# A change to a kernel

A Trainium2 kernel in raw Bass for eight cores. Each change is traced through the code before it is run; then its result is given, and at the end why.

## The inputs

From the reference program:

~~~python
kernel_name = 'mk_xattn_ffn_d2_seqx_r8_0dd54a'
~~~

The reference program's inputs, by name, type and shape, before any split over the cores:

~~~text
x: float32 [8, 256, 256]
ctx_2048: float32 [8, 64, 256]
L0_xattn_ln_w: float32 [256]
L0_xattn_ln_b: float32 [256]
L0_xattn_wq: float32 [2048, 256]
L0_xattn_wq_scale: float32 []
L0_xattn_q_in_scale: float32 [256]
L0_xattn_wqx: float32 [2048, 256]
L0_xattn_wqx_scale: float32 []
L0_xattn_qx_in_scale: float32 [256]
L0_xattn_wk: float32 [1024, 256]
L0_xattn_wk_scale: float32 []
L0_xattn_k_in_scale: float32 [256]
L0_xattn_wv: float32 [1024, 256]
L0_xattn_wv_scale: float32 []
L0_xattn_v_in_scale: float32 [256]
L0_xattn_w_kv_x: float32 [2048, 256]
L0_xattn_qln_w: float32 [128]
L0_xattn_qln_b: float32 [128]
L0_xattn_kln_w: float32 [128]
L0_xattn_kln_b: float32 [128]
L0_xattn_qxln_w: float32 [128]
L0_xattn_qxln_b: float32 [128]
L0_xattn_kxln_w: float32 [128]
L0_xattn_kxln_b: float32 [128]
L0_xattn_wproj: float32 [256, 4096]
L0_xattn_proj_w_scale: float32 []
L0_xattn_proj_in_scale: float32 []
L0_xattn_proj_smooth: float32 [4096]
L0_ffn_expert_bias: float32 [8]
L0_ffn_gate_w: float32 [8, 256]
L0_ffn_w1: float32 [8, 128, 256]
L0_ffn_w2: float32 [8, 256, 128]
L0_ffn_w3: float32 [8, 128, 256]
L0_ffn_sw1: float32 [128, 256]
L0_ffn_sw2: float32 [256, 128]
L0_ffn_sw3: float32 [128, 256]
L1_xattn_wq: float32 [256, 256]
L1_xattn_bq: float32 [256]
L1_xattn_wkv: float32 [512, 256]
L1_xattn_bkv: float32 [512]
L1_xattn_wp: float32 [256, 256]
L1_xattn_bp: float32 [256]
L1_ffn_select_weight: float32 [8, 256, 8]
L1_ffn_select_mean_diff: float32 [8, 256]
L1_ffn_imp_center: float32 [8]
L1_ffn_imp_slope: float32 [8]
L1_ffn_lora_update: float32 [8, 256, 8]
L1_ffn_lora_degen: float32 [8, 256, 8]
L1_ffn_bias_w: float32 [8, 256]
L1_ffn_debias_w: float32 [8, 256]
~~~

## The kernel

This version passes the check below. Parts that the changes do not touch are left out, as marked.

~~~python
import concourse.bass as bass
from concourse import mybir
from contextlib import ExitStack
import numpy as np
F32 = mybir.dt.float32
F32R = mybir.dt.float32r
BF16 = mybir.dt.bfloat16
F16 = mybir.dt.float16
U16 = mybir.dt.uint16
U32 = mybir.dt.uint32
ALU = mybir.AluOpType
ACT = mybir.ActivationFunctionType
AX = mybir.AxisListType
CORES = 8
B, S, SC, D, HD = 1, 256, 64, 256, 128
G, NH = 8, 16
KT = D // 128
TT = S // 128
# ... lines 19 to 21 left out
HEAD_SCALE = 1.0 / float(np.sqrt(HD))
Q_IN, QX_IN, K_IN, V_IN = range(4)
# ... lines 24 to 29 left out
        self.engine, self.semaphore, self.count = engine, semaphore, 0
    def tick(self, instruction):
        self.count += 1
        return instruction.then_inc(self.semaphore, 1)
    def settle(self):
        self.engine.wait_ge(self.semaphore, self.count)
# ... lines 36 to 38 left out
def keep_busy(nc, bank, ident, products):
    for _ in range(products):
        nc.tensor.matmul(bank[:, 0:128], ident[:], ident[:], start=True, stop=True)
def spread(column, shape):
    return column.unsqueeze(2).to_broadcast(shape)
class Programs:
    def __init__(self, sync, gpsimd, scalar, vector, tensor):
        self.sync, self.gpsimd, self.scalar, self.vector, self.tensor = sync, gpsimd, scalar, vector, tensor
def attention_layer0(nc, sem, sb, early_sb, ps, P, work, w_q, xs_parts, x, ctxT, x1, x1_ready, ident, minus_half,
                     kT_done, q_done, qT_ready):
    PROJECTED_LATER, CAT_SLOTS = 3, 4
    STEPS = range(-2, NH + PROJECTED_LATER)
    KINDS = (K_IN, Q_IN, QX_IN, V_IN)
    K_BANKS, CK_BANK, V_BANK, CV_BANKS = ((2, 3), (6, 7)), 4, 5, (5, 4)
    CHUNK = 512
    HALF_G = CHUNK // HD
    w_out = sb("w_out", [128, 2 * NH, D], BF16)
    params = sb("params", [128, PARAMS])
    vin = params[:, 0:KT * 6].rearrange("p (t n) -> p t n", t=KT)
# ... lines 58 to 60 left out
    in_scale = sb("in_scale", [128, 4, KT])
    in_affine = sb("in_affine", [128, 4, KT, 2])
# ... lines 63 to 68 left out
    xs_hi, xs_lo = xs_parts[:, 0], xs_parts[:, 1]
    k_rstd = sb("k_rstd", [128, 2, TT, HALF_G])
    k_shift = sb("k_shift", [128, 2, HALF_G])
    kx_var = sb("kx_var", [2 * SC, HALF_G])
    kx_rstd = sb("kx_rstd", [2 * SC, HALF_G])
    kx_shift = sb("kx_shift", [2 * SC, HALF_G])
    kxT = sb("kxT", [128, HALF_G, 2, SC])
    vx = sb("vx", [2 * SC, NG])
    q_stats = sb("q_stats", [128, TT, 4, 3])
# ... lines 78 to 84 left out
    pT = sb("pT", [128, 2, TT, S])
    pxT = sb("pxT", [TT * SC, 2, S])
    y = sb("y", [128, 2, 2 * S], BF16)
    clipped = sb("clipped", [128, 2, 2 * S], F16)
    cat = sb("cat", [128, CAT_SLOTS, 2, S], F16)
    kT, v, qT = (work[:, i * G * S:(i + 1) * G * S] for i in range(3))
    q_work = work[:, 3 * G * S:3 * G * S + 3 * TT * 4 * HD].rearrange("p (a t n) -> p a t n", a=3, t=TT)
    q_raw, q_norm = q_work[:, 0:2], q_work[:, 2]
    kT = kT.rearrange("p (g s) -> p g s", g=G)
# ... lines 94 to 98 left out
    y_in = early_sb("y_in", [128, 4, KT * S], BF16)
    clipped_in = early_sb("clipped_in", [128, 2, KT * S], F16)
    xq = early_sb("xq", [128, 2, KT, S], F16)
    k_stats = early_sb("k_stats", [128, 2, TT, HALF_G, 3])
    k_var = early_sb("k_var", [128, 2, TT, HALF_G])
    k_norm = early_sb("k_norm", [128, TT, NG])
    kx_stats = early_sb("kx_stats", [2 * SC, HALF_G, 3])
    kx_norm = early_sb("kx_norm", [2 * SC, CHUNK])
    ps_q, ps_s = ps[:, 0:2], ps[:, 2:4]
    ps_pxT = ps[:, 4, 0:128]
# ... lines 109 to 115 stand in the diff
    (params_in, ctx_in, w_kx_in, w_vx_in, w_k0_in, w_k1_in, w_v0_in, w_v1_in, w_out_in, x_in, consts_ready,
     scales_ready, exp_warmed, blocks_zeroed) = semaphores(
        "params_in ctx_in w_kx_in w_vx_in w_k0_in w_k1_in w_v0_in w_v1_in w_out_in x_in consts_ready scales_ready "
        "exp_warmed blocks_zeroed")
    w_q_in = [sem(f"a0_w_q{g}_in") for g in range(G)]
    (x_var_ready, x_rstd_ready, z_ready, zT_done, affine_ready, y_in_ready, xq_ready, xs_hi_ready,
     xs_ready) = semaphores("x_var_ready x_rstd_ready z_ready zT_done affine_ready y_in_ready xq_ready xs_hi_ready "
                            "xs_ready")
# ... lines 124 to 131 stand in the diff
    (scores_done, top_ready, exp_ready, p_ready, pT_done, pT_ready, pv_done, y_ready, cat_ready,
     out_done) = semaphores("scores_done top_ready exp_ready p_ready pT_done pT_ready pv_done y_ready cat_ready out_done")
    dve_order, pool_order = semaphores("dve_order pool_order")
    def head(i):
        return 0 <= i < NH
    def scored(step):
        return {-2: 0, -1: -1}.get(step, step + 1)
    def group_at(step, ahead):
        g, odd = divmod(step + ahead, 2)
        return g if not odd and 0 <= g < G else None
    def raws_done(g):
        return TT * g
    def sync(sp):
        sp.dma_start(x[:], P["x"][0].rearrange("(p t) d -> p t d", p=128)).then_inc(x_in, 16)
        sp.dma_start(params[:], P["params"]).then_inc(params_in, 16)
        sp.dma_start(ctxT[:].rearrange("p t a s -> p (t a s)"), P["ctxT"]).then_inc(ctx_in, 16)
        for which, loaded in enumerate((w_kx_in, w_vx_in)):
            for half in range(2):
                sp.dma_start(w_kvx[:, which, half].rearrange("p t n -> p (t n)"), P["w_kvx"][which, half]
                             ).then_inc(loaded, 16)
    def gpsimd(pool, beside):
        pool_ticks = Ticks(pool, pool_order)
        tick, settle = pool_ticks.tick, pool_ticks.settle
        def keys_or_values_in(which, half, loaded):
            nc.gpsimd.dma_start(w_kv[:, which, half].rearrange("p t n -> p (t n)"), P["w_kv"][which, half]
                                ).then_inc(loaded, 16)
        def queries_in(g):
            nc.gpsimd.dma_start(w_q[:, g].rearrange("p t n -> p (t n)"), P["w_q"][g]).then_inc(w_q_in[g], 16)
        def output_in():
            nc.gpsimd.dma_start(w_out[:].rearrange("p c n -> p (c n)"), P["w_out"]).then_inc(w_out_in, 16)
        def power(var, out, var_ready, value, ready):
            pool.wait_ge(var_ready, value)
            rows, columns = out.shape
            nc.gpsimd.tensor_tensor(out, var, minus_half[0:rows, 0:columns], ALU.pow).then_inc(ready, 1)
# ... lines 166 to 172 left out
        def queries_normalised(g):
            pool.wait_ge(q_shift_ready, g + 1)
            wait(pool, qT_done, 2 * g)
            for j in range(4):
                cols = slice(j * HD, (j + 1) * HD)
# ... lines 178 to 180 left out
        nc.gpsimd.memset(minus_half[:], -0.5).then_inc(consts_ready, 1)
# ... lines 182 to 184 left out
        nc.gpsimd.affine_select(out=ident[:], in_=ident[:], compare_op=ALU.not_equal, fill=1.0, base=0,
# ... lines 186 to 189 left out
        power(mv[:, :, 1], rstd[:], x_var_ready, 1, x_rstd_ready)
# ... lines 191 to 198 left out
        power(kx_var[:], kx_rstd[:], kx_var_ready, 1, kx_rstd_ready)
        keys_power(1)
        for g in range(4, G):
            queries_in(g)
        for n in STEPS:
            if (g := group_at(n, 4)) is not None:
                queries_power(g)
            if (g := group_at(n, 4)) is not None:
                queries_normalised(g)
# ... lines 208 to 231 stand in the diff
                                 ).then_inc(vx_ready, 1)
        def keys_normalised(half):
            act.wait_ge(k_shift_ready, half + 1)
            for j in range(HALF_G):
                at = half * CHUNK + j * HD
                last = nc.scalar.activation(k_norm[:, 0, at:at + HD], ps[:, K_BANKS[half][0], j * HD:(j + 1) * HD],
                                            ACT.Identity, scale=k_rstd[:, half, 0, j:j + 1],
                                            bias=k_shift[:, half, j:j + 1])
            last.then_inc(k_norm0_ready, 1)
        def keys_out(half):
            act.wait_ge(kT_done, 2 * half + 1)
            first = half * HALF_G
            nc.scalar.activation(kT[:, first:first + 2].rearrange("p g s -> p (g s)"), ps[:, K_BANKS[half][0]],
                                 ACT.Identity, scale=vec[:, 2:3], bias=vec[:, 3:4]).then_inc(kT0_ready, 1)
        def values_out(half):
            act.wait_ge(v_done, 2 * half + 1)
            nc.scalar.activation(v[:, 0, half * CHUNK:(half + 1) * CHUNK], ps[:, V_BANK], ACT.Copy
                                 ).then_inc(v0_ready, 1)
        def first_queries_normalised():
            act.wait_ge(q_shift_ready, 1)
            for j in range(4):
                cols = slice(j * HD, (j + 1) * HD)
                last = nc.scalar.activation(q_norm[:, 0, cols], ps_q[:, 0, cols], ACT.Identity,
                                            scale=q_rstd[:, 0, j:j + 1], bias=q_shift[:, j:j + 1])
            last.then_inc(q_norm0_ready, 1)
        def first_queries_out():
            act.wait_ge(qT_done, 1)
            nc.scalar.activation(qT[:, 0, 0, :], ps_q[:, 0, :], ACT.Identity, scale=q_affine[:, 0, 0:1],
                                 bias=q_affine[:, 0, 1:2]).then_inc(qT_ready, 1)
        def queries_raw(g):
            for t in range(TT):
                act.wait_ge(q_done, TT * g + t + 1)
                wait(act, (q_norm0_ready, q_norm1_ready)[t], g - 1)
                nc.scalar.activation(q_raw[:, g % 2, t, :], ps_q[:, t, :], ACT.Copy).then_inc(q_raw_ready, 1)
        def queries_out(g):
            for kind in range(2):
                act.wait_ge(qT_done, 2 * g + kind + 1)
                wait(act, scores_done, TT * (2 * g - 2))
                nc.scalar.activation(qT[:, g % 2, kind, :], ps_q[:, kind, :], ACT.Identity,
                                     scale=q_affine[:, kind, 0:1], bias=q_affine[:, kind, 1:2]).then_inc(qT_ready, 1)
        def exponentials(i):
            s = i % 2
            wait(act, pT_done, i - 1)
            for t in range(TT):
# ... lines 276 to 278 left out
                nc.scalar.activation(px[:, s, t], ps_s[:, t, S:S + SC], ACT.Exp, bias=top[:, s, t, 1:2],
                                     accum_out=total[:, s, t, 1:2]).then_inc(exp_ready, 1)
        def probabilities_out(i):
# ... lines 282 to 284 left out
            for t in range(TT):
                keys, rows = slice(t * SC, (t + 1) * SC), slice(t * 128, (t + 1) * 128)
                last = nc.scalar.activation(pxT[keys, i % 2, rows], ps_pxT[keys], ACT.Copy)
            last.then_inc(pT_ready, 1)
        def over_smooth(i):
            act.wait_ge(pv_done, i + 1)
            wait(act, cat_ready, i - 1)
            for part in range(2):
                c = part * NH + i
                last = nc.scalar.activation(y[:, i % 2, part * S:(part + 1) * S], ps_o[i][:, part, :], ACT.Copy,
# ... lines 295 to 297 left out
        nc.scalar.activation(exp_warm[:], minus_half[:, 0:1], ACT.Exp).then_inc(exp_warmed, 1)
        act.wait_ge(affine_ready, 1)
        act.wait_ge(zT_done, 1)
        input_scaled(0)
        input_scaled(1)
        act.wait_ge(scales_ready, 1)
# ... lines 304 to 328 stand in the diff
            if n >= 0 and head(scored(n)):
                exponentials(scored(n))
            if n == 0:
                act.wait_ge(blocks_zeroed, 1)
            if n == NH - 1:
# ... lines 334 to 339 left out
    def vector(dve, beside):
        ticks = Ticks(dve, dve_order)
        tick, settle = ticks.tick, ticks.settle
        def input_parameters():
            for kind in range(4):
                tick(nc.vector.tensor_scalar(inv_in[:, kind, :], vin[:, :, 2 + kind], FP8_SHIFT, None, ALU.mult))
# ... lines 346 to 348 left out
            for i, kind in enumerate(KINDS):
                last = nc.vector.tensor_tensor(in_affine[:, kind], vin[:, :, 0:2],
                                               spread(inv_in[:, kind], [128, KT, 2]), ALU.mult)
            last.then_inc(affine_ready, 1)
        def parameters():
# ... lines 354 to 360 left out
            for kind in range(2):
                tick(nc.vector.tensor_scalar(q_affine[:, kind, :], vec[:, 4 * kind:4 * kind + 2], HEAD_SCALE, None,
                                             ALU.mult))
            settle()
            nc.vector.tensor_copy(in_scale[:, 0, 0:1], in_scale[:, 0, 0:1]).then_inc(scales_ready, 1)
        def statistics(src):
# ... lines 367 to 372 left out
            nc.vector.tensor_scalar(mv[:, :, 1], mv[:, :, 1], 1.0 + EPS, EPS * EPS, ALU.mult, ALU.add
                                    ).then_inc(x_var_ready, 1)
        def normalised():
            dve.wait_ge(x_rstd_ready, 1)
            for t in range(TT):
                last = nc.vector.tensor_scalar(z[:, t, :], x[:, t, :], mv[:, t, 0:1], rstd[:, t:t + 1],
                                               ALU.subtract, ALU.mult)
            last.then_inc(z_ready, 1)
        def fp8_rounded(values, clipped, out):
            tick(nc.vector.tensor_scalar(clipped, values, FP8_TOP, -FP8_TOP, ALU.min, ALU.max))
# ... lines 383 to 388 stand in the diff
            fp8_rounded(y_in[:, i], clipped_in[:, i % 2], xq[:, i % 2].rearrange("p k s -> p (k s)")
# ... lines 390 to 395 stand in the diff
                    in1=xs_hi[:, KINDS[i], kt, :].bitcast(F32), op0=ALU.mult, op1=ALU.subtract)
            last.then_inc(xs_ready, 1)
        def pair_statistics(stats, src):
            tick(nc.vector.bn_stats(stats.rearrange("p a n -> p (a n)"), src.rearrange("p (a f) -> p f a", a=2)))
# ... lines 400 to 410 stand in the diff
            dve.wait_ge(k_rstd_ready, half + 1)
            nc.vector.scalar_tensor_tensor(out=k_shift[:, half], in0=k_stats[:, half, 0, :, 1], scalar=-1.0,
                                           in1=k_rstd[:, half, 0], op0=ALU.mult, op1=ALU.mult
                                           ).then_inc(k_shift_ready, 1)
        def keys_normalised(half):
            for j in range(HALF_G):
                at = half * CHUNK + j * HD
                last = nc.vector.tensor_scalar(k_norm[:, 1, at:at + HD], ps[:, K_BANKS[half][1], j * HD:(j + 1) * HD],
                                               k_stats[:, half, 1, j, 1:2], k_rstd[:, half, 1, j:j + 1], ALU.subtract,
                                               ALU.mult)
            last.then_inc(k_norm1_ready, 1)
        def keys_out(half):
            dve.wait_ge(kT_done, 2 * half + 2)
            first = half * HALF_G + 2
            nc.vector.tensor_scalar(kT[:, first:first + 2].rearrange("p g s -> p (g s)"), ps[:, K_BANKS[half][1]],
                                    vec[:, 2:3], vec[:, 3:4], ALU.mult, ALU.add).then_inc(kT1_ready, 1)
        def values_out(half):
            dve.wait_ge(v_done, 2 * half + 2)
            nc.vector.tensor_copy(v[:, 1, half * CHUNK:(half + 1) * CHUNK], ps[:, V_BANK]).then_inc(v1_ready, 1)
        def context_statistics():
            dve.wait_ge(kx_done, 1)
            for j in range(0, HALF_G, 2):
                pair_statistics(kx_stats[:, j:j + 2], ps_kx[:, j * HD:(j + 2) * HD])
            variances(kx_var[:], kx_stats[:, :, 2], kx_var_ready)
        def context_shifts():
# ... lines 436 to 450 stand in the diff
                last = nc.vector.tensor_scalar(q_norm[:, 1, cols], ps_q[:, 1, cols], q_stats[:, 1, j, 1:2],
                                               q_rstd[:, 1, j:j + 1], ALU.subtract, ALU.mult)
            last.then_inc(q_norm1_ready, 1)
        def first_queries_out():
            dve.wait_ge(qT_done, 2)
            nc.vector.tensor_scalar(qT[:, 0, 1, :], ps_q[:, 1, :], q_affine[:, 1, 0:1], q_affine[:, 1, 1:2], ALU.mult,
                                    ALU.add).then_inc(qT_ready, 1)
        def query_statistics(g):
            for t in range(TT):
                dve.wait_ge(q_raw_ready, raws_done(g - 1) + t + 1)
                wait(dve, q_norm1_ready, g)
                for j in range(0, 4, 2):
                    pair_statistics(q_stats[:, t, j:j + 2], q_raw[:, g % 2, t, j * HD:(j + 2) * HD])
        def query_variances():
            variances(q_var[:], q_stats[:, :, :, 2], q_var_ready)
        def query_shifts(g):
            dve.wait_ge(q_rstd_ready, g + 1)
            wait(dve, q_norm0_ready, g)
            nc.vector.scalar_tensor_tensor(out=q_shift[:], in0=q_stats[:, 0, :, 1], scalar=-1.0, in1=q_rstd[:, 0, :],
                                           op0=ALU.mult, op1=ALU.mult).then_inc(q_shift_ready, 1)
        def queries_normalised(g):
            wait(dve, qT_done, 2 * g)
            for j in range(4):
                cols = slice(j * HD, (j + 1) * HD)
# ... lines 475 to 477 left out
        def tops(i):
            s = i % 2
            for t in range(TT):
                dve.wait_ge(scores_done, TT * i + t + 1)
                nc.vector.tensor_reduce(top[:, s, t, 0:1], ps_s[:, t, 0:S], AX.X, ALU.max, negate=True)
                nc.vector.tensor_reduce(top[:, s, t, 1:2], ps_s[:, t, S:S + SC], AX.X, ALU.max, negate=True
# ... lines 484 to 499 left out
        def result(t):
            dve.wait_ge(out_done, NH)
            nc.vector.scalar_tensor_tensor(out=x1[:, t], in0=ps_out[:, t], scalar=out_scale[:, 0:1], in1=x[:, t],
                                           op0=ALU.mult, op1=ALU.add).then_inc(x1_ready, 1)
        dve.wait_ge(x_in, 16)
        statistics(x)
        dve.wait_ge(params_in, 16)
# ... lines 507 to 546 stand in the diff
                queries_normalised(1)
            if head(n - 2):
                output_rounded(n - 2)
            if (g := group_at(n, 5)) is not None:
                query_statistics(g)
            if n >= 0 and head(scored(n)):
                probabilities(scored(n))
            if (g := group_at(n, 4)) is not None and g != 1:
                query_shifts(g)
                queries_normalised(g)
            beside(n)
        return result
# ... lines 559 to 569 stand in the diff
            rows = slice(t * 128, (t + 1) * 128)
            for kt in range(KT):
                for n, part in enumerate((xs_hi, xs_lo)):
                    last = nc.tensor.matmul(out, part[:, kind, kt, rows], w[:, kt], start=kt + n == 0,
                                            stop=kt + n == KT)
            if done:
                last.then_inc(done, 1)
        def context_keys():
            pe.wait_ge(ctx_in, 16)
            pe.wait_ge(w_kx_in, 32)
            for kt in range(KT):
                for c in range(2):
                    last = nc.tensor.matmul(ps[c * SC:(c + 1) * SC, CK_BANK], ctxT[:, kt, 0],
                                            w_kvx[:, 0, c, kt], start=kt == 0, stop=kt == KT - 1,
# ... lines 584 to 590 stand in the diff
            last.then_inc(kxT_done, 1)
        def context_values(c):
            pe.wait_ge((v1_ready, kxT_ready)[c], (2, 1)[c])
            pe.wait_ge(w_vx_in, 32)
            for kt in range(KT):
                last = nc.tensor.matmul(ps[:, CV_BANKS[c]], ctxT[:, kt].rearrange("p a s -> p (a s)"),
                                        w_kvx[:, 1, c, kt], start=kt == 0, stop=kt == KT - 1)
            last.then_inc(vx_done, 1)
        def keys(half):
            pe.wait_ge((w_k0_in, w_k1_in)[half], 16)
            pe.wait_ge(xs_ready, KINDS.index(K_IN) + 1)
            for t in range(TT):
                linear(ps[:, K_BANKS[half][t]], K_IN, t, w_kv[:, 0, half], k_done)
        def keys_transposed(half):
            pe.wait_ge(k_norm0_ready, half + 1)
            pe.wait_ge(k_norm1_ready, half + 1)
            for i in range(2):
                for gg in range(2):
                    for t in range(TT):
                        g = half * HALF_G + 2 * i + gg
                        last = nc.tensor.transpose(ps[:, K_BANKS[half][i], gg * S + t * 128:gg * S + (t + 1) * 128],
                                                   k_norm[:, t, g * HD:(g + 1) * HD], ident[:])
                last.then_inc(kT_done, 1)
        def values(t, half):
            pe.wait_ge((w_v0_in, w_v1_in)[half], 16)
            pe.wait_ge(xs_ready, KINDS.index(V_IN) + 1)
            if t:
                pe.wait_ge(v0_ready, half + 1)
            elif half:
                pe.wait_ge(v1_ready, half)
            linear(ps[:, V_BANK], V_IN, t, w_kv[:, 1, half], v_done)
        def queries(g):
            pe.wait_ge(w_q_in[g], 16)
            wait(pe, q_raw_ready, raws_done(g - 1))
            wait(pe, qT_ready, 2 if g == 1 else 2 * g - 2)
            places = [(n, t) for t in range(TT) for n in range(2)]
            for n, t in places if g else sorted(places):
                kind, cols = (Q_IN, QX_IN)[n], slice(n * 2 * HD, (n + 1) * 2 * HD)
                pe.wait_ge(xs_ready, KINDS.index(kind) + 1)
                linear(ps_q[:, t, cols], kind, t, w_q[:, g, :, cols], q_done if n else None)
# ... lines 631 to 642 left out
        def scores(i):
            g, s = divmod(i, 2)
            pe.wait_ge(qT_ready, 2 * g + 2)
            if i == 0:
                for ready in (kT0_ready, kT1_ready):
                    pe.wait_ge(ready, 1)
                pe.wait_ge(kxT_ready, 1)
# ... lines 650 to 655 left out
        def probabilities_transposed(i):
            s = i % 2
            wait(pe, pT_ready, i)
            if i == 0:
                pe.wait_ge(vx_ready, 2)
            for t in range(TT):
                pe.wait_ge(p_ready, TT * i + t + 1)
                rows = slice(t * 128, (t + 1) * 128)
                for k in range(TT):
                    nc.tensor.transpose(ps_pT[:, k, rows], p[:, s, t, k * 128:(k + 1) * 128], ident[:])
            nc.tensor.transpose(ps_pxT, px[:, s].rearrange("p t s -> p (t s)"), ident[:]).then_inc(pT_done, 1)
        def values_weighted(i):
            g, s = divmod(i, 2)
            cols = slice(g * HD, (g + 1) * HD)
# ... lines 670 to 672 left out
            if i == 0:
                for ready in (v0_ready, v1_ready, kT0_ready, kT1_ready):
                    pe.wait_ge(ready, 2)
            for k in range(TT):
                nc.tensor.matmul(ps_o[i][:, 0, :], v[:, k, cols], pT[:, s, k, :], start=k == 0, stop=k == TT - 1)
            nc.tensor.matmul(ps_o[i][:, 1, :], vx[:, cols], pxT[:, s, :], start=True, stop=True).then_inc(pv_done, 1)
        def projected(i):
            pe.wait_ge(cat_ready, i + 1)
            if i == 0:
                pe.wait_ge(w_out_in, 16)
            for part in range(2):
                for t in range(TT):
                    last = nc.tensor.matmul(ps_out[:, t, :], cat[:, i % CAT_SLOTS, part, t * 128:(t + 1) * 128],
                                            w_out[:, part * NH + i, :], start=i + part + t == 0,
# ... lines 687 to 711 stand in the diff
                probabilities_transposed(n)
                values_weighted(n - 1)
                values_weighted(n)
            else:
                if head(n - 1) and n < NH:
                    values_weighted(n - 1)
                if head(n):
                    probabilities_transposed(n)
            if head(n - PROJECTED_LATER):
# ... lines 721 to 727 stand in the diff
def row_tile_layers(nc, sem, sb, ps, P, work, w_q, xs_parts, ctx2T, x1, x1_ready, ident, minus_half, freed, freed_at,
                    queries_done, queries_done_at, queries_left, queries_left_at, out, out_stored):
    E, HID = 8, 128
    NE = E + 1
    UNITS = TT * NE
    ORDER = (E, *range(E))
# ... lines 734 to 782 left out
    half = sb("half", [128, TT, NE])
# ... lines 784 to 806 left out
    values = sb("values", [128, D])
# ... lines 808 to 842 left out
    def semaphores(prefix, names):
        return [sem(prefix + name) for name in names.split()]
    (moe_in, a1_in, f1_in, consts_ready, masks_made, w_whole_ready, diag_ready, own_ready, kk_done, kk_ready, vv_done,
     wT_done, wT_ready, scales_done, wp_scale_ready, bq_over_ready, k_blocks_ready, v_blocks_ready,
     late_order) = semaphores(
        "late_", "moe_in a1_in f1_in consts_ready masks_made w_whole_ready diag_ready own_ready kk_done kk_ready vv_done "
        "wT_done wT_ready scales_done wp_scale_ready bq_over_ready k_blocks_ready v_blocks_ready order")
    (m_var_ready, m_rstd_ready, z_ready, zT_done, zT_ready, logits_done, m_exp_ready, chosen_ready, up_high_in,
     up_low_ready, zT_high_ready, zT_low_ready, up_done, th_ready,
     h_ready, hT_done, hT_ready, down_done, x2_ready) = semaphores(
# ... lines 853 to 855 left out
    (a_var_ready, a_rstd_ready, whole_ready, wholeT_done, xT_ready, q_done, qT_ready, scores_done, shifted_ready,
     a_exp_ready, pT_done, pT_ready, o_done, o_whole_ready, oT_done, oqT_ready, out_done, biased_ready,
     x3_ready) = semaphores(
        "a1_", "var_ready rstd_ready whole_ready wholeT_done xT_ready q_done qT_ready scores_done shifted_ready "
        "exp_ready pT_done pT_ready o_done o_whole_ready oT_done oqT_ready out_done biased_ready x3_ready")
    (f_var_ready, f_rstd_ready, rows_ready, rowsT_done, rowsT_ready, zz_ready, dots_done, norm_ready, sq_ready,
     arg_ready, f_exp_ready, f_chosen_ready, cT_done, cT_ready, back_done, twice_ready, result_ready) = semaphores(
# ... lines 863 to 876 left out
    def sync(sp):
# ... lines 878 to 893 left out
        for t in range(TT):
            sp.wait_ge(result_ready, t + 1)
            sp.dma_start(out.rearrange("(p t) d -> p t d", p=128)[:, t], scaled[:, t]).then_inc(out_stored, 16)
        sp.wait_ge(out_stored, 16 * TT)
    def gpsimd(pool):
# ... lines 899 to 931 left out
        def biased(t):
            pool.wait_ge(x2_ready, t + 1)
            pool.wait_ge(a1_in, A1_IN)
            nc.gpsimd.tensor_tensor(x2_biased[:, t], x2[:, t], bp_rows[:], ALU.add).then_inc(biased_ready, 1)
        def twice_kept(t):
            pool.wait_ge(rows_ready, t + 1)
            nc.gpsimd.tensor_tensor(twice[:, t], x3[:, t], rows[:, t], ALU.add).then_inc(twice_ready, 1)
# ... lines 939 to 945 left out
        def up_highs():
            pool.wait_ge(queries_done, TT * UP_HIGH_GROUPS)
            nc.gpsimd.dma_start(all_up_high, P["up"]).then_inc(up_high_in, 16)
# ... lines 949 to 961 left out
    def scalar(act):
# ... lines 963 to 966 left out
        def keys_out():
            act.wait_ge(kk_done, 1)
            act.wait_ge(a1_in, A1_IN)
            for ot in range(OT):
                last = nc.scalar.activation(keysT[:, ot], ps[:, KK_BANK, ot * SC:(ot + 1) * SC], ACT.Identity,
                                            bias=bk[:, ot:ot + 1])
            last.then_inc(kk_ready, 1)
# ... lines 974 to 976 left out
        def rows_out(t):
            act.wait_ge(zT_done, t + 1)
# ... lines 979 to 1002 left out
        def queries_out(t):
            act.wait_ge(q_done, t + 1)
# ... lines 1005 to 1007 left out
            last.then_inc(qT_ready, 1)
# ... lines 1009 to 1033 left out
        def chosen_out():
            act.wait_ge(cT_done, 1)
            nc.scalar.activation(chosenT[:], ps[0:BACK, TURN_BANKS[0], 0:S], ACT.Copy).then_inc(cT_ready, 1)
# ... lines 1037 to 1077 left out
    def vector(dve):
        ticks = Ticks(dve, late_order)
        tick, settle = ticks.tick, ticks.settle
# ... lines 1081 to 1133 left out
        def variance_ready(layer, t, ready):
            settle()
            nc.vector.tensor_scalar(mv[:, layer, t, 1:2], mv[:, layer, t, 1:2], EPS, None, ALU.add).then_inc(ready, 1)
# ... lines 1137 to 1144 left out
        def experts_statistics(t):
            dve.wait_ge(x1_ready, t + 1)
# ... lines 1147 to 1187 left out
        def experts_added(t):
            dve.wait_ge(down_done, NE * (t + 1))
            nc.vector.tensor_tensor(x2[:, t], ps[:, SUM_BANKS[t], 0:D], x1[:, t], ALU.add).then_inc(x2_ready, 1)
# ... lines 1191 to 1210 left out
        def shifted(t, ot):
# ... lines 1212 to 1216 left out
            nc.vector.tensor_tensor(p[:, t, ot * HALF:(ot + 1) * HALF].rearrange("p (h s) -> p h s", s=SC), scores,
                                    spread(top[:, t, heads], [128, HPT, SC]), ALU.subtract).then_inc(shifted_ready, 1)
# ... lines 1219 to 1240 left out
        def attention_added(t):
            dve.wait_ge(biased_ready, t + 1)
            settle()
            nc.vector.tensor_tensor(x3[:, t], scaled[:, t], x2_biased[:, t], ALU.add).then_inc(x3_ready, 1)
# ... lines 1245 to 1301 left out
        def adapted():
            settle()
            for t in range(TT):
                dve.wait_ge(back_done, t + 1)
                nc.vector.scalar_tensor_tensor(out=scaled[:, t], in0=ps[:, CHAIN_BANKS[t], 0:D],
                                               scalar=f_best[:, t, 0:1], in1=kept[:, t], op0=ALU.mult,
                                               op1=ALU.subtract).then_inc(result_ready, 1)
# ... lines 1309 to 1373 left out
    def tensor(pe):
# ... lines 1375 to 1400 left out
        def scales_along_rows():
            pe.wait_ge(diag_ready, 1)
            pe.wait_ge(consts_ready, 8)
            pe.wait_ge(x1_ready, TT)
# ... lines 1405 to 1410 left out
        def rows_transposed(t):
            pe.wait_ge(z_ready, t + 1)
# ... lines 1413 to 1434 left out
        def hidden_transposed(u):
            pe.wait_ge(h_ready, u + 1)
            wait(pe, hT_ready, u)
            nc.tensor.transpose(ps[:, HT_BANK, 0:128], h[:, u % 2], ident[:]).then_inc(hT_done, 1)
# ... lines 1439 to 1451 left out
        def queries(t):
            pe.wait_ge(xT_ready, t + 1)
            pe.wait_ge(bq_over_ready, 1)
            for ot in range(OT):
                cols = slice(ot * 128, (ot + 1) * 128)
                into = ps[:, CHAIN_BANKS[t], cols]
                for kt in range(KT):
                    nc.tensor.matmul(into, wT[:, 0, kt, cols], xT[:, t, kt], start=kt == 0, stop=False)
                last = nc.tensor.matmul(into, bq_over[:, cols], inv_row[:, t], start=False, stop=True)
            last.then_inc(q_done, 1)
        def scores(t, ot):
            pe.wait_ge(qT_ready, t + 1)
# ... lines 1464 to 1585 left out
def megakernel(nc, P, out):
    sem = nc.alloc_semaphore
    out_stored = sem("out_stored")
    with nc.cleanup_on_exit(), ExitStack() as kept:
        def kept_sb(name, shape, dt=F32):
            return kept.enter_context(nc.sbuf_tensor(name, shape, dt))
        x, x1 = kept_sb("x", [128, TT, D]), kept_sb("x1", [128, TT, D])
        ctxT = kept_sb("ctxT", [128, KT, 2, SC])
        ident = kept_sb("ident", [128, 128])
        minus_half = kept_sb("minus_half", [128, TT * G])
        work = kept_sb("work", [128, 3 * G * S + 3 * TT * 4 * HD])
        ps = kept.enter_context(nc.psum_tensor("ps", [128, 8, 512], F32))
        w_q = kept_sb("w_q", [128, G, KT, 4 * HD], F32R)
        xs_parts = kept_sb("xs_parts", [128, 2, 4, KT, S], F32R)
        x1_ready, kT_done, q_done, qT_ready = (
            sem(name) for name in ("x1_ready", "a0_kT_done", "a0_q_done", "a0_qT_ready"))
        with ExitStack() as early:
            def sb(name, shape, dt=F32):
                return kept.enter_context(nc.sbuf_tensor("a0_" + name, shape, dt))
            def early_sb(name, shape, dt=F32):
                return early.enter_context(nc.sbuf_tensor("a0_" + name, shape, dt))
            attention0 = attention_layer0(nc, sem, sb, early_sb, ps, P, work, w_q, xs_parts, x, ctxT, x1, x1_ready, ident,
                                          minus_half, kT_done, q_done, qT_ready)
        def late_sb(name, shape, dt=F32):
            return kept.enter_context(nc.sbuf_tensor("late_" + name, shape, dt))
        late = row_tile_layers(nc, sem, late_sb, ps, P, work, w_q, xs_parts, ctxT, x1, x1_ready, ident, minus_half, kT_done,
                               2 * TT, q_done, TT * G, qT_ready, 2 * G, out[0], out_stored)
        block = kept.enter_context(nc.Block())
        @block.sync
        def _(sp):
            attention0.sync(sp)
            late.sync(sp)
        @block.gpsimd
        def _(pool):
            beside, layers = late.gpsimd(pool)
            attention0.gpsimd(pool, beside)
            layers()
        @block.scalar
        def _(act):
            beside, layers = late.scalar(act)
# ... lines 1626 to 1628 left out
        def _(dve):
            beside, layers = late.vector(dve)
# ... lines 1631 to 1633 left out
        def _(pe):
            beside, layers = late.tensor(pe)
            attention0.tensor(pe, beside)
            layers()
def kernel(**inputs):
# ... lines 1639 to 1690 left out
    P = {name[3:]: nc.dram_tensor(name, a.shape, F32, kind="ExternalInput").ap() for name, a in cores[0].items()}
# ... lines 1692 to 1695 left out
~~~

## The check

Each version is built for the chip and then run in the instruction-level simulator with its race detector on. The run must end, and the outputs must be finite and agree with the reference within bounds. A version can fail by a data race, a semaphore race, a deadlock, NaN or inf, wrong values, a read of memory that it has not written, or a refusal by the build. The simulator fills memory that was never written with NaN and refuses most reads of bytes that still belong to an earlier tile.

## Change 1, to the kernel above

~~~diff
--- before.py
+++ after.py
@@ -109,7 +109,7 @@
     ps_pT = ps[:, 5].rearrange("p (k s) -> p k s", k=TT)
     ps_o = [ps[:, b].rearrange("p (i s) -> p i s", i=2) for b in (*[6] * (NH - 1), 2)]
     ps_out = ps[:, 7].rearrange("p (t d) -> p t d", t=TT)
-    ps_zT = ps[:, 5].rearrange("p (k s) -> p k s", k=KT)
+    ps_zT = [ps[:, b, 0:S] for b in (5, 4)]
     ps_kx = ps[0:2 * SC, CK_BANK]
     def semaphores(names):
         return [sem("a0_" + name) for name in names.split()]
@@ -124,8 +124,8 @@
     (k_done, k_var_ready, k_rstd_ready, k_shift_ready, k_norm0_ready, k_norm1_ready, kT0_ready, kT1_ready, v_done,
      v0_ready, v1_ready) = semaphores("k_done k_var_ready k_rstd_ready k_shift_ready k_norm0_ready k_norm1_ready "
                                       "kT0_ready kT1_ready v_done v0_ready v1_ready")
-    (kx_done, kx_var_ready, kx_rstd_ready, kx_shift_ready, kx_norm_ready, kxT_done, kxT_ready, vx_done,
-     vx_ready) = semaphores("kx_done kx_var_ready kx_rstd_ready kx_shift_ready kx_norm_ready kxT_done kxT_ready "
+    (kx_done, kx_var_ready, kx_rstd_ready, kx_shift_ready, kx_norm0_ready, kx_norm1_ready, kxT_done, kxT_ready, vx_done,
+     vx_ready) = semaphores("kx_done kx_var_ready kx_rstd_ready kx_shift_ready kx_norm0_ready kx_norm1_ready kxT_done kxT_ready "
                             "vx_done vx_ready")
     (q_raw_ready, q_var_ready, q_rstd_ready, q_shift_ready, q_norm0_ready, q_norm1_ready, qT_done) = semaphores(
         "q_raw_ready q_var_ready q_rstd_ready q_shift_ready q_norm0_ready q_norm1_ready qT_done")
@@ -208,24 +208,24 @@
             beside(n)
     def scalar(act, beside):
         def input_scaled(i):
-            for kt in range(KT):
-                last = nc.scalar.activation(y_in[:, i, kt * S:(kt + 1) * S], ps_zT[:, kt, :], ACT.Identity,
+            for kt in range(KT if i else 1):
+                last = nc.scalar.activation(y_in[:, i, kt * S:(kt + 1) * S], ps_zT[kt], ACT.Identity,
                                             scale=in_affine[:, KINDS[i], kt, 0:1], bias=in_affine[:, KINDS[i], kt, 1:2])
             last.then_inc(y_in_ready, 1)
         def input_high(i):
             act.wait_ge(xq_ready, i + 1)
-            for kt in range(KT):
+            for kt in range(KT if i else 1):
                 last = nc.scalar.activation(xs_hi[:, KINDS[i], kt, :], xq[:, i % 2, kt, :], ACT.Copy,
                                             scale=in_scale[:, KINDS[i], kt:kt + 1])
             last.then_inc(xs_hi_ready, 1)
         def context_normalised():
             act.wait_ge(kx_shift_ready, 1)
             act.wait_ge(kx_rstd_ready, 1)
-            for j in range(HALF_G):
+            for j in range(HALF_G // 2):
                 cols = slice(j * HD, (j + 1) * HD)
                 last = nc.scalar.activation(kx_norm[:, cols], ps_kx[:, cols], ACT.Identity, scale=kx_rstd[:, j:j + 1],
                                             bias=kx_shift[:, j:j + 1])
-            last.then_inc(kx_norm_ready, 1)
+            last.then_inc(kx_norm0_ready, 1)
         def context_values_out(c):
             act.wait_ge(vx_done, c + 1)
             nc.scalar.activation(vx[:, c * CHUNK:(c + 1) * CHUNK], ps[:, CV_BANKS[c]], ACT.Copy
@@ -304,25 +304,27 @@
         input_high(0)
         input_scaled(2)
         input_high(1)
+        input_high(2)
         input_scaled(3)
-        input_high(2)
         input_high(3)
         keys_normalised(0)
-        keys_out(0)
         values_out(0)
         first_queries_normalised()
+        keys_out(0)
         context_normalised()
         first_queries_out()
         values_out(1)
         for n in STEPS:
             if n == -2:
                 exponentials(0)
+                keys_normalised(1)
                 queries_raw(1)
-                keys_normalised(1)
-                for c in range(2):
-                    context_values_out(c)
                 keys_out(1)
-            if (g := group_at(n, 5)) is not None:
+                context_values_out(0)
+            if n == -1:
+                queries_raw(2)
+                context_values_out(1)
+            if (g := group_at(n, 5)) is not None and n >= 0:
                 queries_raw(g)
             if g := group_at(n, 2):
                 queries_out(g)
@@ -383,6 +385,18 @@
             settle()
             return nc.vector.tensor_scalar(out.bitcast(U16), clipped.bitcast(U16), FP8_TIES, FP8_TIES, ALU.add,
                                            ALU.subtract)
+        def first_input_scaled():
+            dve.wait_ge(affine_ready, 1)
+            dve.wait_ge(zT_done, 1)
+            kind, kt = KINDS[0], 1
+            tick(nc.vector.tensor_scalar(y_in[:, 0, kt * S:(kt + 1) * S], ps_zT[kt], in_affine[:, kind, kt, 0:1],
+                                         in_affine[:, kind, kt, 1:2], ALU.mult, ALU.add))
+            settle()
+        def first_input_high():
+            dve.wait_ge(xq_ready, 1)
+            kind, kt = KINDS[0], 1
+            tick(nc.vector.tensor_scalar(xs_hi[:, kind, kt, :], xq[:, 0, kt, :], in_scale[:, kind, kt:kt + 1], None,
+                                         ALU.mult))
         def input_rounded(i):
             dve.wait_ge(y_in_ready, i + 1)
             wait(dve, xs_ready, i - 1)
@@ -390,6 +404,8 @@
                         ).then_inc(xq_ready, 1)
         def input_low(i):
             dve.wait_ge(xs_hi_ready, i + 1)
+            if i == 0:
+                settle()
             for kt in range(KT):
                 last = nc.vector.scalar_tensor_tensor(
                     out=xs_lo[:, KINDS[i], kt, :], in0=xq[:, i % 2, kt, :], scalar=in_scale[:, KINDS[i], kt:kt + 1],
@@ -400,11 +416,11 @@
         def variances(var, stats, ready):
             settle()
             nc.vector.tensor_scalar(var, stats, 1.0 / HD, EPS, ALU.mult, ALU.add).then_inc(ready, 1)
-        def key_statistics(half):
-            for t in range(TT):
-                dve.wait_ge(k_done, 2 * half + t + 1)
-                for j in range(0, HALF_G, 2):
-                    pair_statistics(k_stats[:, half, t, j:j + 2], ps[:, K_BANKS[half][t], j * HD:(j + 2) * HD])
+        def key_statistics(half, t):
+            dve.wait_ge(k_done, 2 * half + t + 1)
+            for j in range(0, HALF_G, 2):
+                pair_statistics(k_stats[:, half, t, j:j + 2], ps[:, K_BANKS[half][t], j * HD:(j + 2) * HD])
+        def key_variances(half):
             variances(k_var[:, half].rearrange("p t g -> p (t g)"),
                       k_stats[:, half].rearrange("p t g n -> p (t g) n")[:, :, 2], k_var_ready)
         def key_shifts(half):
@@ -436,15 +452,20 @@
             dve.wait_ge(kx_rstd_ready, 1)
             nc.vector.scalar_tensor_tensor(out=kx_shift[:], in0=kx_stats[:, :, 1], scalar=-1.0, in1=kx_rstd[:],
                                            op0=ALU.mult, op1=ALU.mult).then_inc(kx_shift_ready, 1)
+        def context_normalised():
+            for j in range(HALF_G // 2, HALF_G):
+                cols = slice(j * HD, (j + 1) * HD)
+                last = nc.vector.tensor_scalar(kx_norm[:, cols], ps_kx[:, cols], kx_stats[:, j, 1:2],
+                                               kx_rstd[:, j:j + 1], ALU.subtract, ALU.mult)
+            last.then_inc(kx_norm1_ready, 1)
         def context_keys_out():
             dve.wait_ge(kxT_done, 1)
             nc.vector.tensor_scalar(kxT[:].rearrange("p g a s -> p (g a s)"), ps[:, CK_BANK], vec[:, 6:7], vec[:, 7:8],
                                     ALU.mult, ALU.add).then_inc(kxT_ready, 1)
-        def first_query_statistics():
-            for t in range(TT):
-                dve.wait_ge(q_done, t + 1)
-                for j in range(0, 4, 2):
-                    pair_statistics(q_stats[:, t, j:j + 2], ps_q[:, t, j * HD:(j + 2) * HD])
+        def first_query_statistics(t):
+            dve.wait_ge(q_done, t + 1)
+            for j in range(0, 4, 2):
+                pair_statistics(q_stats[:, t, j:j + 2], ps_q[:, t, j * HD:(j + 2) * HD])
         def first_queries_normalised():
             for j in range(4):
                 cols = slice(j * HD, (j + 1) * HD)
@@ -507,40 +528,48 @@
         input_parameters()
         normalised()
         parameters()
+        first_input_scaled()
         input_rounded(0)
+        first_input_high()
         input_rounded(1)
         input_low(0)
         input_rounded(2)
         input_low(1)
+        key_statistics(0, 0)
         input_low(2)
         input_rounded(3)
-        key_statistics(0)
-        first_query_statistics()
+        key_statistics(0, 1)
+        key_variances(0)
+        first_query_statistics(0)
+        input_low(3)
+        key_shifts(0)
+        first_query_statistics(1)
         query_variances()
-        key_shifts(0)
+        keys_normalised(0)
         context_statistics()
-        keys_normalised(0)
-        input_low(3)
         query_shifts(0)
         first_queries_normalised()
+        context_shifts()
+        context_normalised()
         keys_out(0)
-        context_shifts()
+        values_out(0)
         first_queries_out()
-        values_out(0)
         context_keys_out()
-        key_statistics(1)
-        values_out(1)
-        key_shifts(1)
-        keys_normalised(1)
+        for t in range(TT):
+            key_statistics(1, t)
+        key_variances(1)
         for n in STEPS:
             if head(scored(n)):
                 tops(scored(n))
             if (g := group_at(n, 4)) is not None and g != 1:
                 query_variances()
             if n == -2:
+                key_shifts(1)
                 probabilities(0)
+                keys_normalised(1)
                 query_statistics(1)
                 query_variances()
+                values_out(1)
                 keys_out(1)
             if n == -1:
                 query_shifts(1)
@@ -559,11 +588,11 @@
     def tensor(pe, beside):
         def rows_transposed():
             pe.wait_ge(consts_ready, 2)
-            keep_busy(nc, ps[:, 0], ident, 18)
+            keep_busy(nc, ps[:, 0], ident, 11)
             pe.wait_ge(z_ready, 1)
             for t in range(TT):
                 for kt in range(KT):
-                    last = nc.tensor.transpose(ps_zT[:, kt, t * 128:(t + 1) * 128], z[:, t, kt * 128:(kt + 1) * 128],
+                    last = nc.tensor.transpose(ps_zT[kt][:, t * 128:(t + 1) * 128], z[:, t, kt * 128:(kt + 1) * 128],
                                                ident[:])
             last.then_inc(zT_done, 1)
         def linear(out, kind, t, w, done):
@@ -584,7 +613,8 @@
                                             skip_group_check=True)
             last.then_inc(kx_done, 1)
         def context_keys_transposed():
-            pe.wait_ge(kx_norm_ready, 1)
+            pe.wait_ge(kx_norm0_ready, 1)
+            pe.wait_ge(kx_norm1_ready, 1)
             for j in range(HALF_G):
                 last = nc.tensor.transpose(ps[:, CK_BANK, j * 2 * SC:(j + 1) * 2 * SC],
                                            kx_norm[:, j * HD:(j + 1) * HD], ident[:])
@@ -687,25 +717,26 @@
                                             stop=i == NH - 1 and part == 1, skip_group_check=True)
             last.then_inc(out_done, 1)
         rows_transposed()
-        keep_busy(nc, ps[:, 0], ident, 28)
+        keep_busy(nc, ps[:, 0], ident, 13)
         keys(0)
         queries(0)
         context_keys()
+        values(0, 0)
         keys(1)
-        values(0, 0)
         keys_transposed(0)
         values(1, 0)
         queries_transposed(0)
         context_keys_transposed()
         values(0, 1)
-        values(1, 1)
         for n in STEPS:
             if n == -2:
                 scores(0)
                 queries(1)
-                for c in range(2):
-                    context_values(c)
+                values(1, 1)
                 keys_transposed(1)
+                context_values(0)
+                queries(2)
+                context_values(1)
             if n >= 0 and head(scored(n)):
                 scores(scored(n))
             if n == NH - 1:
@@ -721,7 +752,7 @@
                 projected(n - PROJECTED_LATER)
             if g := group_at(n, 3):
                 queries_transposed(g)
-            if (g := group_at(n, 6)) is not None:
+            if (g := group_at(n, 6)) is not None and n >= 0:
                 queries(g)
             beside(n)
     return Programs(sync=sync, gpsimd=gpsimd, scalar=scalar, vector=vector, tensor=tensor)
~~~

### Trace

1. Hunks in order.
- `ps_zT` becomes a list: kt=0 in bank 5, kt=1 in bank 4, columns 0:256.
- `kx_norm_ready` splits into `kx_norm0_ready` and `kx_norm1_ready`.
- ACT: input 0 does only kt=0. `context_normalised` does j=0,1. `input_high(2)` moves before `input_scaled(3)`. `keys_out(0)`, `keys_normalised(1)`, the context value copies and `queries_raw(2)` move.
- DVE: new `first_input_scaled`, `first_input_high` and a settle in `input_low(0)`. `key_statistics` and `first_query_statistics` split per t. New `context_normalised` for j=2,3. Several calls are reordered.
- PE: fewer warm products (11, 13). Transposes go into two banks. `values(0, 0)` comes before `keys(1)`. `values(1, 1)`, `queries(2)` and `context_values` move into n=-2.

2. Does the split of input 0 order its own data? ACT writes `y_in[:, 0]` columns 0:256, y_in_ready=1. DVE writes columns 256:512 after `dve.wait_ge(affine_ready, 1)` and `zT_done`, then `settle()`. `input_rounded(0)` waits y_in_ready>=1, so both halves are in place. `first_input_high` waits xq_ready>=1 and reads `xq[:, 0, 1]`. It is ticked, and `input_low(0)` waits xs_hi_ready>=1 and settles, so both halves of `xs_hi` precede xs_ready=1. Slot 0 of xq is rewritten by `input_rounded(2)` only after `wait(dve, xs_ready, 1)`. `in_scale` is settled in `parameters()`, which ends with a settle before `scales_ready`. Operands: a PSUM input and SBUF pointer scalars, legal on VectorE. This part closes.

3. Do the moved queries keep their count? group_at(-2,6) = divmod(4,2) = g 2, now taken explicitly at n=-2; at n=-1 the argument 5 is odd. group_at(-1,5) = g 2, now explicit `queries_raw(2)`. The guards `n >= 0` remove exactly those two calls. At n=0, group_at(0,6) gives g=3; its raw copy falls at n=1, as 1+5=6. At the end, n=8 gives g=7 for `queries`. No duplicate or loss.

4. Can the new order lock up? PE at n=-2: `queries(2)` needs q_raw_ready>=2. ACT gives it in `queries_raw(1)`, before `keys_out(1)` and `context_values_out(0)`. `values(1, 1)` needs v0_ready>=2, from ACT `values_out(1)` after v_done>=3, given by `values(0, 1)` before the loop. `context_values(0)` needs v1_ready>=2, from DVE `values_out(1)` after v_done>=4. `queries_raw(2)` waits q_done 5 and 6, and `context_values_out(1)` follows it on ACT as `context_values(1)` follows `queries(2)` on PE. DVE `probabilities(0)` depends on ACT `exponentials(0)`, which stands ahead of `keys_normalised(1)`. No cycle shows in the printed lines.

5. `kx_norm` halves: ACT writes columns 0:256, DVE 256:512; PE waits for both names. DVE `context_normalised` follows `context_shifts`, whose wait is `dve.wait_ge(kx_rstd_ready, 1)`; the statistics were settled in `variances`. The data is ordered. Both engines, however, read bank 4 on the same partitions, and neither waits for the other: ACT starts from kx_shift_ready, and DVE goes straight on from that increment. The Trainium skill (PSUM) states that two engines reading one bank × quadrant at once collide, reads against reads included. Whether the detector counts two reads is not shown, but this is unordered.

6. Bank 4 also carries zT kt=1 early on. DVE `first_input_scaled` reads it, while ACT goes from `input_scaled(0)` (bank 5 only) to `input_scaled(1)`, whose second trip reads bank 4. There is no wait between these two. Again a read pair on one bank.

7. Who overwrites zT's banks? Bank 5 is first rewritten by `values(0, 0)`, which has `pe.wait_ge(xs_ready, KINDS.index(V_IN) + 1)`, that is 4. xs_ready=4 follows `input_low(3)`, xs_hi_ready 4, and hence `input_scaled(3)` on ACT. Bank 5 closes.

8. Bank 4 (CK_BANK) is first rewritten by `context_keys`: `ps[c * SC:(c + 1) * SC, CK_BANK]`, all 512 columns, partitions 0:64 and 64:128. Its waits are `pe.wait_ge(ctx_in, 16)` and `pe.wait_ge(w_kx_in, 32)`, both DMA counts from SP. Earlier PE waits: `keys(0)` has xs_ready>=1; `queries(0)` has xs_ready>=2, then >=3 for QX_IN (KINDS index 2). Its waits on `q_raw_ready` and `qT_ready` have targets of -2 and are no ordering. So the strongest knowledge PE holds is xs_ready=3.

9. Does xs_ready=3 imply that `input_scaled(3)` has read bank 4? The third increment is `input_low(2)`, behind xs_hi_ready>=3, given by `input_high(2)`. The new ACT sequence is `input_high(1)`, `input_high(2)`, `input_scaled(3)`, `input_high(3)`. The read by `input_scaled(3)` comes after the increment. On DVE, `input_rounded(3)`, the step that waits y_in_ready>=4, stands after `input_low(2)`. So no chain leads from that ACT read to the PE write. Before the change `input_scaled(3)` preceded `input_high(2)`, and zT was in bank 5 anyway; both protections go.

10. Could another wait supply the order? `linear` shows no wait, and `context_keys` and `queries` are printed in full. `key_statistics(0, 0)` before `input_low(2)` waits only for k_done. Nothing orders ACT's read of `ps_zT[1]` for V_IN with PE's first write of kx. The overlap is real bytes: columns 0:256 of bank 4, all 128 partitions. In time ACT's read probably comes first, since it has no wait of its own, but that is timing and not a semaphore.

11. Weighing: the counts, the halves and the moved groups hold. The clearest fault is the unordered ACT read against the PE write in bank 4; the read pairs in the same bank by ACT and DVE add to it, and `input_scaled(1)` against `first_input_scaled` would be the earliest. All are of one class, and the detector is expected to report an unordered access to PSUM bank 4.

Verdict before the run: it fails with a data race (chance of passing: 7 in 100).

### Result

The version failed with a data race.

~~~text
PsumBankConflict: PSUM bank conflict (core 0): Activation READ(ps) and the earlier DVE READ(ps) both use PSUM bank 4, partitions 0-31, and nothing orders them: the earlier instruction is DVE instruction #27 and engine Activation is only synchronized with DVE instructions through #16.
Prior Instruction I-836 : DVE TensorScalarPtr wait:S[a0_zT_done]>=1 out=[dt.bfloat16@a0_y_in_set+256:[[2048, 128], [1, 256]]] in=[dt.float32@ps_set+2048:[[4096, 128], [1, 256]], dt.float32@a0_in_affine_set+10:[[16, 128], [1, 1]], dt.float32@a0_in_affine_set+11:[[16, 128], [1, 1]]] op0=AluOpType.mult reverse0=False op1=AluOpType.add reverse1=False apply_transpose=False is_tensor_scalar_addr=False is_scalar_tensor_tensor=False is_tensor_tensor_scan=False negate_second_output=False  update:S[a0_dve_order]++1
Current Instruction I-228 : ACT Activation out=[dt.bfloat16@a0_y_in_set+768:[[2048, 128], [1, 256]]] in=[dt.float32@ps_set+2048:[[4096, 128], [1, 256]], dt.float32@a0_in_affine_set+3:[[16, 128], [1, 1]], dt.float32@a0_in_affine_set+2:[[16, 128], [1, 1]], 0] func=ActivationFunctionType.Identity  update:S[a0_y_in_ready]++1
~~~

## Trying a fix

Step 6 found this fault: I-836 (DVE #27) is `first_input_scaled`, I-228 is kt=1 of `input_scaled(1)`, both on bank 4; ACT knows DVE only through #16. The patch orders this pair, step 5's reads and the read and write of steps 8 to 10.

~~~diff
--- before.py
+++ after.py
@@ -210,4 +210,6 @@
         def input_scaled(i):
             for kt in range(KT if i else 1):
+                if i == 1 and kt == 1:
+                    act.wait_ge(xq_ready, 1)
                 last = nc.scalar.activation(y_in[:, i, kt * S:(kt + 1) * S], ps_zT[kt], ACT.Identity,
                                             scale=in_affine[:, KINDS[i], kt, 0:1], bias=in_affine[:, KINDS[i], kt, 1:2])
@@ -222,4 +224,5 @@
             act.wait_ge(kx_shift_ready, 1)
             act.wait_ge(kx_rstd_ready, 1)
+            act.wait_ge(kx_norm1_ready, 1)
             for j in range(HALF_G // 2):
                 cols = slice(j * HD, (j + 1) * HD)
@@ -607,4 +610,5 @@
             pe.wait_ge(ctx_in, 16)
             pe.wait_ge(w_kx_in, 32)
+            pe.wait_ge(y_in_ready, 4)
             for kt in range(KT):
                 for c in range(2):
~~~

`xq_ready` 1 follows the settled DVE read and needs only `input_scaled(0)`. `kx_norm1_ready` 1 follows DVE's half of the context keys, which needs nothing from ACT's half. `y_in_ready` reaches exactly 4 without anything from `context_keys`. So no wait closes a cycle, and no semaphore is added. The remaining risk is another bank conflict or a pool order in left-out lines, now that many calls have moved; the printed banks show none. Chance of passing: 83 in 100.

The patched version failed with a data race.

~~~text
RaceCondition: Single-core race (core 0)
WRITE(late_gate_w) without proper synchronization with prior op WRITE(a0_w_kvx) that updates a0_w_vx_in to 16, but this WRITE only waited on a0_w_vx_in >= 0. Both are SDMA packets (numbered per (queue, engine) ring, over the whole run, in the order their producers registered them): prior is packets on HWDGE queue of SP (qSPDynamicHW) engines 0,1,2,3,4,5,6,7,8,9,10,11,12,13,14,15 (#5 on engine 0); current is packets on HWDGE queue of SP (qSPDynamicHW) engines 0,1,2,3,4,5,6,7,8,9,10,11,12,13,14,15 (#7 on engine 0): same ring (engine 0), but no packet from #5 up to (not including) #7 carries DMB  [cut]
[cut]
~~~

### A second try, on top of the first

The bank 4 message is gone; another fault, hidden by it, shows, and its text is cut. An SP DMA writes `late_gate_w` over bytes of `a0_w_kvx` knowing only `a0_w_vx_in` >= 0. The late layers receive `kT_done` with the target `2 * TT` = 4 as `freed`; their SP wait on it is likely in left-out lines. The fourth `kT_done` increment ends `keys_transposed(1)`. The kernel ran `context_values`, with `pe.wait_ge(w_vx_in, 32)`, before it, so 4 meant `w_kvx` was loaded and read. Change 1 put `keys_transposed(1)` ahead of both `context_values` calls. A repair must put them before that increment again; a wait for the load alone would leave PE's reads of `w_kvx` open. Moving `keys_transposed(1)` after `context_values(1)` covers both and keeps `queries(2)` early.

~~~diff
--- before.py
+++ after.py
@@ -738,8 +738,8 @@
                 queries(1)
                 values(1, 1)
-                keys_transposed(1)
                 context_values(0)
                 queries(2)
                 context_values(1)
+                keys_transposed(1)
             if n >= 0 and head(scored(n)):
                 scores(scored(n))
~~~

`kT_done` 4 again follows PE's last reads of `w_kvx` and its wait for `w_vx_in` 32. The new order needs `v1_ready` 2, `q_raw_ready` 2 and `kxT_ready` 1, all given before ACT or DVE reaches `keys_out(1)`, so no cycle appears. Banks 6 and 7 stay apart from 5, 4, 0 and 1. What remains is another reuse of early memory in left-out lines, which seems the smaller risk. Chance of passing: 86 in 100.

The patched version passed the check.

The run confirms that both reported faults are gone; the patched version was not run on a chip. The patch cures both. `xq_ready` 1 also waits for `input_rounded(0)`, and the read pair of step 5 gives up its overlap. `keys_transposed(1)` loses its early place. The waits for step 5 and for steps 8 to 10 were not tested alone. "A repair must put them before that increment again" is false: a late wait for `vx_done` 2 would also do. The SP wait on `kT_done` was a guess at left-out lines; the pass after one PE call was moved agrees with it, but the wait itself is not printed.

## Why change 1 failed

The rule that decides the first fault is the bank rule of the message, reads included, which the Trainium skill's PSUM page also states: two engines may not use one bank in the same 32-partition quadrant without an order between them, even where neither writes. Before the change ScalarE alone read `ps_zT`, and it alone read the context keys in `context_normalised`, so those reads were not by two engines.

The second fault has another rule. One count that frees a whole region stands for every load, every read and every other write of that region, so each must be ordered before the increment that reaches the target, unless the new write is ordered after it in another way. The message names only the load; that the reads need the same order follows from the code. For the half of `w_kvx` that `context_values` reads, only the place of `context_values` in PE's program gave that order. Waiting for the load would not be enough, as a new write must also follow the reads.

By the skill page, overlapping reads on a chip raise `PSUM_COLLISION` and mostly return wrong data, so the first fault could give wrong results on a chip where the two reads overlap; this was not run.

The trace in hindsight. Step 6 decided the first run: it names the reported pair, and step 11 puts it earliest, though step 11 calls the ACT read against the PE write the clearest fault. That fault, steps 8 to 10, is sound on the printed lines but was never reported by a run. The patched version orders it with `pe.wait_ge(y_in_ready, 4)`.

The step 5 pair is ordered as well, by `act.wait_ge(kx_norm1_ready, 1)`. No run shows it failing, but the first message settles step 5's doubt whether two reads count: they do.

The trace missed the second fault. Step 4 follows the moved PE calls for a lock-up only, and step 11 lets the moved groups hold. Neither asks what `kT_done` 4 tells the late layers, which take it as `freed`, once `context_values` comes after `keys_transposed(1)`.

Step 1 is wrong in one detail: of the three calls it names, only `values(1, 1)` moves into n=-2. `context_values` and, by `group_at(-2, 6)`, `queries(2)` already stood there and change their place within it.

To carry over. When a PSUM read is moved from one engine to another, check that every access to that bank and quadrant left on the first engine is ordered with the moved read, before or after it, even where both only read. When calls on one engine are reordered, check also what each count that frees memory still stands for.
